# A change to a kernel

A Trainium2 kernel in Tile for eight cores. Each change is traced through the code before it is run; then its result is given, and at the end why.

## The inputs

From the reference program:

~~~python
kernel_name = 'mk_cond_seq_d2_seqx_r4_2fb039'
~~~

The reference program's inputs, by name, type and shape, before any split over the cores:

~~~text
x: bfloat16 [32, 256, 256]
cond_1024: bfloat16 [32, 256]
L0_cond_norm1_w: bfloat16 [256]
L0_cond_film1_w: bfloat16 [256, 512]
L0_cond_film1_b: bfloat16 [512]
L0_cond_q_w: bfloat16 [256, 256]
L0_cond_q_b: bfloat16 [256]
L0_cond_k_w: bfloat16 [256, 256]
L0_cond_k_b: bfloat16 [256]
L0_cond_v_w: bfloat16 [256, 256]
L0_cond_v_b: bfloat16 [256]
L0_cond_proj_w: bfloat16 [256, 256]
L0_cond_proj_b: bfloat16 [256]
L0_cond_norm2_w: bfloat16 [256]
L0_cond_film2_w: bfloat16 [256, 512]
L0_cond_film2_b: bfloat16 [512]
L0_cond_mlp_w1: bfloat16 [256, 1024]
L0_cond_mlp_b1: bfloat16 [1024]
L0_cond_mlp_w2: bfloat16 [1024, 256]
L0_cond_mlp_b2: bfloat16 [256]
L1_cond_w_ada: bfloat16 [256, 1536]
L1_cond_b_ada: bfloat16 [1536]
L1_cond_w_qkv: bfloat16 [256, 768]
L1_cond_w_proj: bfloat16 [256, 256]
L1_cond_b_proj: bfloat16 [256]
L1_cond_w_mlp1: bfloat16 [256, 1024]
L1_cond_b_mlp1: bfloat16 [1024]
L1_cond_w_mlp2: bfloat16 [1024, 256]
L1_cond_b_mlp2: bfloat16 [256]
~~~

## The kernel

This version passes the check below. Parts that the changes do not touch are left out, as marked.

~~~python
from contextlib import ExitStack
from concourse import mybir
from concourse.libnrt import PhysicalAddress
from concourse.masks import make_identity
from concourse.replica_groups import get_dma_mask_from_physical, logical_to_physical_core_id
F32 = mybir.dt.float32
BF = mybir.dt.bfloat16
AF = mybir.ActivationFunctionType
ALU = mybir.AluOpType
AX = mybir.AxisListType
POOL = mybir.EngineType.Pool
NOSYNC = mybir.DependencyInfo(mybir.DependencyClass.NoSync, mybir.DependencyReason.DATA)
NB = 4
T = 256
EPS = 1e-6
def input_shard_spec():
    c = ("core_a", "core_b", "hbm")
    return {"x": (c, None, None), "cond_1024": (c, None)}
LAT = {"T": 190, "A": 190, "V": 150, "P": 150, "D": 0, "S": 0}
SAME = {"T": 0, "A": 140, "V": 100, "P": 60, "S": 0}
TABLE_LOAD = 1283
SCARCE = {"S": 1, "T": 1, "A": 1, "V": 0.8, "P": 0.2}
WARM = 27000.0
COLD = 5400.0
SLACK = 0.05
LIFT = {
    "setup": (0,),
    "l0": (300, -600, -7600, -5300),
    "mlp0": (-7600, -28800),
    "pre": (6400, 2700, 500, -900),
    "attn": (4200, -1600, 0, -700),
    "post": (0, -1700, 0, -400),
    "mlp1": (-4100, -3200, -23000),
    "zs": (-1800, 0, 4900, 6700, -4200),
}
BONUS = {}
class Slot:
    def __init__(self, plan, kind):
        self.plan, self.kind, self.left, self.end, self.bank = plan, kind, 0, 0.0, None
        self.last = {}
    def f32(self):
        b = self.plan.psum[:, self.bank, :]
        return b
    def pair(self):
        return self.plan.psum[:, self.bank : self.bank + 2, :]
    def bf16(self):
        return self.plan.psum[:, self.bank, :].bitcast(BF)
class Op:
    __slots__ = ("opts", "fn", "deps", "users", "slot", "phase", "bonus", "prio", "lift", "gate", "start", "end", "eng", "first", "idx")
class Plan:
    KINDS = {
        "any": [(b,) for b in (4, 5, 6, 7, 0, 1, 2, 3)],
        "up": [(b,) for b in (0, 1, 2, 3)],
        "one": [(b,) for b in (4, 5, 6, 7)],
        "pair": [(0, 1), (2, 3)],
    }
    def __init__(self, psum):
        self.psum, self.ops, self.writer, self.lift = psum, [], {}, 0
    def slot(self, kind):
        return Slot(self, kind)
    def op(self, opts, fn, r=(), w=(), slot=None, phase=None, gate=None, bonus=0, after=()):
        o = Op()
        o.opts = dict(opts) if not isinstance(opts, tuple) else {opts[0]: opts[1]}
        o.fn, o.slot, o.phase, o.lift, o.gate = fn, slot, phase, self.lift, gate
        o.bonus = bonus + (BONUS.get(w[0], 0) if w else 0)
        o.deps = []
        for k in r:
            for d in self.writer[k]:
                if d not in o.deps:
                    o.deps.append(d)
        for d in after:
            if d not in o.deps:
                o.deps.append(d)
        for k in w:
            self.writer.setdefault(k, []).append(o)
        o.users, o.start, o.end, o.eng = [], None, None, None
        o.idx = len(self.ops)
        o.first = False
        if slot is not None:
            if not slot.left:
                o.first = True
            slot.left += 1
        for d in o.deps:
            d.users.append(o)
        self.ops.append(o)
        return o
    def load(self, key, t):
        o = self.op(("D", 0), None, w=(key,))
        o.start = o.end = t
        o.eng = "D"
    def order(self):
        phases, gates, work = {}, {}, {}
        for o in self.ops:
            if o.phase is not None:
                phases[o.phase] = phases.get(o.phase, 0) + 1
                work[o.phase] = work.get(o.phase, TABLE_LOAD) + min(o.opts.values())
            if o.gate is not None:
                gates[o.gate] = gates.get(o.gate, 0) + 1
        for o in reversed(self.ops):
            c = min(o.opts.values())
            rest = max([u.prio + LAT[min(o.opts, key=o.opts.get)] for u in o.users], default=0)
            if o.phase is not None:
                rest = max(rest, sum(w for p, w in work.items() if p > o.phase))
            o.prio = c + o.bonus + rest
        holders = [None] * 8
        holders[7] = Slot(self, "any")
        holders[7].end = WARM
        cur_phase = min(phases)
        free = {"T": 0.0, "A": 0.0, "V": 0.0, "P": 0.0, "S": 0.0}
        waiting = {o: sum(1 for d in o.deps if d.eng is None) for o in self.ops if o.eng is None}
        ready = [o for o, n in waiting.items() if n == 0]
        for o in self.ops:
            o.prio += o.lift
        done = []
        def slot_time(o):
            best = None
            for banks in self.KINDS[o.slot.kind]:
                t = 0.0
                for b in banks:
                    h = holders[b]
                    if h is not None:
                        if h.left:
                            t = None
                            break
                        t = max(t, h.end)
                if t is not None and (best is None or t < best[0]):
                    best = (t, banks)
            return best
        while ready:
            urgent = max(o.prio for o in ready)
            best_by_eng = {}
            for o in ready:
                if o.phase is not None and o.phase > cur_phase:
                    continue
                if o.gate is not None and any(n for g, n in gates.items() if g < o.gate):
                    continue
                sl = None
                if o.first:
                    sl = slot_time(o)
                    if sl is None:
                        continue
                ways = []
                for e, c in o.opts.items():
                    t = free[e]
                    for d in o.deps:
                        t = max(t, d.end + (LAT[d.eng] if d.eng != e else SAME[e]))
                    if sl:
                        t = max(t, sl[0] + 200)
                    if o.slot is not None:
                        for g, end in o.slot.last.items():
                            if g != e:
                                t = max(t, end + LAT[g])
                    if e == "T" and t < COLD:
                        c *= 1.62
                    ways.append((t + c, t, e, c))
                limit = min(ways)[0] + SLACK * (urgent - o.prio)
                _, t, e, c = min((x for x in ways if x[0] <= limit), key=lambda x: (SCARCE[x[2]] * x[3], x[0]))
                key = (max(t, free[e] + 40), -o.prio, o.idx)
                if e not in best_by_eng or key < best_by_eng[e][0]:
                    best_by_eng[e] = (key, o, t, c, sl)
            assert best_by_eng, "no operation can start"
            e = min(best_by_eng, key=lambda x: best_by_eng[x][2])
            _, o, t, c, sl = best_by_eng[e]
            o.start, o.end, o.eng = t, t + c, e
            free[e] = o.end
            if o.phase is not None:
                phases[o.phase] -= 1
                if not phases[o.phase]:
                    later = [p for p in phases if p > cur_phase]
                    if o.phase == cur_phase and later:
                        cur_phase = min(later)
                        sw = Op()
                        sw.start, sw.eng, sw.idx, sw.fn = free["A"], "A", o.idx, self.tables[cur_phase]
                        free["A"] += TABLE_LOAD
                        sw.end = free["A"]
                        done.append(sw)
            if o.gate is not None:
                gates[o.gate] -= 1
            if o.slot is not None:
                if o.first:
                    o.slot.bank = sl[1][0]
                    for b in sl[1]:
                        holders[b] = o.slot
                o.slot.left -= 1
                o.slot.end = max(o.slot.end, o.end)
                o.slot.last[e] = o.end
            done.append(o)
            ready.remove(o)
            for u in o.users:
                waiting[u] -= 1
                if not waiting[u]:
                    ready.append(u)
        assert not any(waiting.values()), "operations left over"
        return sorted(done, key=lambda o: (o.start, o.idx))
    def issue(self, keep_warm):
        busy, dummy = 450.0, 107
        for o in self.order():
            if o.eng == "T":
                if o.start < WARM:
                    keep_warm(int((o.start - busy) / dummy))
                busy, dummy = o.end + 50.0, 100
            o.fn(o.eng)
def act_cost(n, ptrs=0, sbuf=False):
    return 50 + 0.8333 * n + 93 * ptrs + (43 if sbuf else 0)
COPY32 = {"A": 477, "V": 598}
COPY16 = {"V": 331, "A": 477}
MM = 131
def kernel(tc, ins, outs):
    nc = tc.nc
    out = outs[0]
    with ExitStack() as es:
        cst = es.enter_context(tc.sbuf_pool(name="cst", bufs=1))
        act = es.enter_context(tc.sbuf_pool(name="act", bufs=1))
        wk = es.enter_context(tc.sbuf_pool(name="wk", bufs=4))
        wk2 = es.enter_context(tc.sbuf_pool(name="wk2", bufs=1))
        ps = es.enter_context(tc.psum_pool(name="ps", bufs=1))
        psum = ps.tile([128, 8, 512], F32, name="psum")
        pl = Plan(psum)
        ident = cst.tile([128, 128], BF, name="ident")
        xtok = [act.tile([128, 2, 256], BF, name=f"xtok{b}") for b in range(NB)]
        stA = cst.tile([8, 128], BF, name="stA")
        stD = cst.tile([6, 128], BF, name="stD")
        stC = cst.tile([6, 128], BF, name="stC")
        stB = cst.tile([40, 128], BF, name="stB")
        wt = {}
        dma = {"sp": 0.0, "act": 60.0, "pool": 1000.0, "bus": 0.0}
        queue = {"sp": nc.sync, "act": nc.scalar, "pool": nc.gpsimd}
        def start(key, q, out_, in_, nbytes, issue=380):
            queue[q].dma_start(out=out_, in_=in_)
            dma["bus"] = max(dma["bus"], dma[q] + 1030.0) + nbytes / 340.0
            dma[q] += {"act": 730, "pool": 440}.get(q, issue)
            pl.load(key, dma["bus"] + 950)
        def load_x(b, issue=380):
            start(f"x{b}", "sp", xtok[b][:], ins["x"][b].rearrange("(t p) d -> p t d", p=128), 131072, issue)
        def load_w(key, rows, cols, q="sp", issue=380):
            t = cst.tile([128, rows // 128, cols], BF, name=key)
            start(key, q, t[:], ins[key][:, :].rearrange("(k p) n -> p k n", p=128), rows * cols * 2, issue)
            wt[key] = t
        def load_v(st, key, row, n, q):
            name = {id(stB): "stB", id(stC): "stC", id(stD): "stD"}[id(st)]
            start(name, q, st[row : row + n, :], ins[key][:].rearrange("(r c) -> r c", c=128), n * 256)
        nc.scalar.preload_act_table_set("natural_log_exp_and_others")
        load_x(0)
        load_w("L0_cond_k_w", 256, 256, "act")
        load_w("L0_cond_q_w", 256, 256, "sp", 720)
        start("stA", "act", stA[:], ins["cond_1024"][:, :].rearrange("b (f c) -> (b f) c", c=128), 2048)
        load_v(stD, "L0_cond_film1_b", 2, 4, "act")
        load_w("L0_cond_film1_w", 256, 512, "sp", 720)
        load_v(stD, "L0_cond_norm1_w", 0, 2, "pool")
        load_x(1)
        make_identity(nc, ident[:])
        load_v(stC, "L0_cond_q_b", 0, 2, "pool")
        load_v(stC, "L0_cond_v_b", 2, 2, "pool")
        load_v(stC, "L0_cond_proj_b", 4, 2, "pool")
        load_x(2)
        load_x(3)
        load_w("L0_cond_v_w", 256, 256)
        load_w("L0_cond_proj_w", 256, 256)
        load_v(stB, "L0_cond_norm2_w", 0, 2, "sp")
        load_v(stB, "L0_cond_film2_b", 2, 4, "sp")
        load_w("L0_cond_film2_w", 256, 512)
        load_v(stB, "L0_cond_mlp_b1", 6, 8, "sp")
        load_v(stB, "L0_cond_mlp_b2", 14, 2, "sp")
        load_v(stB, "L1_cond_b_ada", 16, 12, "sp")
        load_v(stB, "L1_cond_b_proj", 28, 2, "sp")
        load_v(stB, "L1_cond_b_mlp1", 30, 8, "sp")
        load_v(stB, "L1_cond_b_mlp2", 38, 2, "sp")
        load_w("L0_cond_mlp_w1", 256, 1024)
        load_w("L0_cond_mlp_w2", 1024, 256)
        load_w("L1_cond_w_ada", 256, 1536)
        load_w("L1_cond_w_qkv", 256, 768)
        load_w("L1_cond_w_proj", 256, 256)
        load_w("L1_cond_w_mlp1", 256, 1024)
        load_w("L1_cond_w_mlp2", 1024, 256)
        epst = cst.tile([128, 1], F32, name="epst")
        nc.vector.memset(epst[:], EPS)
        onesm = cst.tile([128, 128], BF, name="onesm")
        nc.vector.memset(onesm[:], 1.0 / 256.0)
        heads = cst.tile([128, 8], F32, name="heads")
        nc.vector.tensor_reduce(heads[:], ident[:].rearrange("p (h c) -> p h c", c=16), axis=AX.X, op=ALU.add)
        zero = cst.tile([128, 1], F32, name="zero")
        nc.vector.memset(zero[:], 0.0)
        one = cst.tile([128, 1], F32, name="one")
        nc.vector.memset(one[:], 1.0)
        mhalf = cst.tile([128, 2], F32, name="mhalf")
        nc.vector.memset(mhalf[:], -0.5)
        vts = []
        for b in range(NB):
            vt = act.tile([128, 2, 16, 17], BF, name=f"vt{b}")
            nc.vector.memset(vt[:, :, :, 16:17], 1.0)
            vts.append(vt)
        pes = [act.tile([128, 2, 2, T], BF, name=f"pe{i}") for i in range(8)]
        ms = cst.tile([128, NB, 2], F32, name="ms")
        rs1 = cst.tile([128, NB, 2], F32, name="rs1")
        vecA = cst.tile([128, 8], F32, name="vecA")
        vecD = cst.tile([128, 6], F32, name="vecD")
        vecC = cst.tile([128, 6], F32, name="vecC")
        condT = cst.tile([128, NB, 2], BF, name="condT")
        vec = cst.tile([128, 40], F32, name="vec")
        qvb = cst.tile([128, 4], BF, name="qvb")
        cbias = cst.tile([128, 4], F32, name="cbias")
        sgm = cst.tile([128, 8], F32, name="sgm")
        siluT = cst.tile([128, NB, 2], BF, name="siluT")
        ada = cst.tile([128, 12, NB], F32, name="ada")
        sh1, sc1, ga1, sh2, sc2, ga2 = (ada[:, 2 * i : 2 * i + 2] for i in range(6))
        gb1 = cst.tile([128, 2, NB], F32, name="gb1")
        gb2 = cst.tile([128, 2, NB], F32, name="gb2")
        st1 = cst.tile([128, 4, NB], F32, name="st1")
        st2 = cst.tile([128, 4, NB], F32, name="st2")
        w2d = {n: cst.tile([128, 2, 256], BF, name=n) for n in ("wqT", "wkT", "wvT", "G", "Wvp")}
        def tiles(name):
            return [act.tile([128, 2, T], BF, name=f"{name}{b}") for b in range(NB)]
        xe, xo, he, ho, qT, ys = (tiles(n) for n in ("xe", "xo", "he", "ho", "qT", "y"))
        kT, zs, zf = xtok, he, ys
        gate_dram = tc.dram_tile([NB, 256], F32, name="gate_dram")
        gate_rows = cst.tile([128, NB, 256], F32, name="gate_rows")
        w2g = [act.tile([128, 8, 256], BF, name=f"w2g{b}") for b in range(NB)]
        recip = cst.tile([128, NB, 2, 2, 8], F32, name="recip")
        clip = cst.tile([128, 128], F32, name="clip")
        mine = cst.tile([128, 1], F32, name="mine")
        every = cst.tile([128, 8, 1], F32, name="every")
        land2 = nc.dram_tensor("land2", [128, 8, NB, 512], BF)
        count = cst.tile([128, 1], BF, name="count")
        onec = cst.tile([128, 1], BF, name="onec")
        nc.vector.memset(onec[:], 1.0)
        bad = cst.tile([1, 1], mybir.dt.int32, name="bad")
        safe = [cst.tile([128, n], d, name=k) for k, n, d in (("skm", T, BF), ("sp", T, BF), ("spT", T, BF), ("smx", 1, F32), ("ssm", 1, F32))]
        safe[2] = safe[2][:].rearrange("p (k t) -> p k t", k=2)
        gs = [act.tile([128, 8, 2, T], BF, name=f"g{i}") for i in range(2)]
        land = [act.tile([128, 7, 2, 256], BF, name=f"land{b}") for b in range(NB)]
        tmp = {}
        def new(name, b, shape=(128, 2, T), dtype=BF):
            t = wk.tile(list(shape), dtype, name=name)
            tmp[name, b] = t
            return t
        def copy(e, o, i):
            if e == "A":
                nc.scalar.activation(o, i, AF.Copy)
            else:
                nc.vector.tensor_copy(o, i)
        def flat(ap):
            return ap.rearrange("p a c -> p (a c)")
        def affine(e, o, i, scale, shift):
            if e == "A":
                nc.scalar.activation(o, i, AF.Identity, bias=shift, scale=scale)
            else:
                (nc.vector if e == "V" else nc.gpsimd).tensor_scalar(o, i, scale, shift, ALU.mult, ALU.add)
        def mm(o, lhsT, rhs, start, stop, **kw):
            nc.tensor.matmul(o, lhsT, rhs, start=start, stop=stop, **kw)
        def linear_fm(s, w, col, h):
            p = s.f32()
            for m in range(2):
                for k in range(2):
                    mm(p[:, m * T : (m + 1) * T], w[:, k, col + m * 128 : col + (m + 1) * 128], h[:, k, :], k == 0, k == 1)
        def linear_tm(s, h, w):
            p = s.f32()
            for t in range(2):
                for k in range(2):
                    mm(p[:, t * 256 : (t + 1) * 256], h[:, k, t * 128 : (t + 1) * 128], w[:, k], k == 0, k == 1)
        def pe_op(cost, fn, r, w, slot=None, **kw):
            return pl.op(("T", cost), lambda e: fn(), r, w, slot, **kw)
        def transpose4(s, src, off=0):
            p = s.bf16()[:, 0:512].rearrange("p (a t) -> p a t", a=2)
            for a in range(2):
                for b in range(2):
                    nc.tensor.transpose(p[:, a, b * 128 : (b + 1) * 128], src[:, b, a * 128 : (a + 1) * 128], ident[:])
        def half16(s):
            return s.bf16()[:, 0:512].rearrange("p (a t) -> p a t", a=2)
        def half32(s):
            return s.f32().rearrange("p (a t) -> p a t", a=2)
        def norm(tag, b, x, xkeys, h, hkey, scale, shift, skeys, center, kind):
            s = pl.slot(kind)
            if center:
                def pair_sum(e):
                    eng = nc.vector if e == "V" else nc.gpsimd
                    eng.tensor_tensor(new("bc", b, (128, T))[:], x[:, 0, :], x[:, 1, :], ALU.add)
                    tmp["ps", b] = tmp["bc", b]
                pl.op({"V": 193, "P": 582}, pair_sum, xkeys, (f"{tag}ps{b}",))
                pe_op(
                    MM, lambda: mm(s.f32()[:, 0:T], onesm[:], tmp["ps", b][:], True, True),
                    (f"{tag}ps{b}",), (f"{tag}mean{b}",), s,
                )
                def sub(e):
                    nc.vector.tensor_tensor(
                        new("xc", b)[:], x[:], s.f32()[:, 0:T].unsqueeze(1).broadcast_to([128, 2, T]), ALU.subtract
                    )
                pl.op({"V": 602}, sub, (f"{tag}mean{b}",), (f"{tag}xc{b}",), s)
                src, ck = (lambda: tmp["xc", b]), (f"{tag}xc{b}",)
            else:
                src, ck = (lambda: x), tuple(xkeys)
            def sq(e):
                a, o = src(), new("sq", b)
                if e == "A":
                    nc.scalar.activation(o[:], a[:], AF.Square)
                else:
                    (nc.vector if e == "V" else nc.gpsimd).tensor_tensor(o[:], a[:], a[:], ALU.mult)
            pl.op({"P": 1107, "V": 335, "A": 520}, sq, ck, (f"{tag}sq{b}",))
            def stat():
                for t in range(2):
                    for k in range(2):
                        mm(
                            s.f32()[:, 256 + t : 257 + t], tmp["sq", b][:, k, t * 128 : (t + 1) * 128], onesm[:, 0:1],
                            k == 0, k == 1,
                        )
            pe_op(100, stat, (f"{tag}sq{b}",), (f"{tag}st{b}",), s)
            def var(e):
                nc.vector.tensor_scalar(new("var", b, (128, 2), F32)[:], s.f32()[:, 256:258], EPS, None, ALU.add)
            pl.op({"V": 67}, var, (f"{tag}st{b}",), (f"{tag}var{b}",), s)
            def rstd(e):
                nc.gpsimd.tensor_tensor(new("rstd", b, (128, 2))[:], tmp["var", b][:], mhalf[:], ALU.pow)
            pl.op({"P": 664}, rstd, (f"{tag}var{b}",), (f"{tag}rs{b}",))
            def spread():
                for t in range(2):
                    mm(
                        s.f32()[:, t * 128 : (t + 1) * 128],
                        tmp["rstd", b][:, t : t + 1].broadcast_to([128, 128]), ident[:], True, True,
                    )
# ... lines 418 to 422 left out
            def scaled(e):
                (nc.vector if e == "V" else nc.gpsimd).tensor_tensor(
                    new("xn", b)[:], src()[:], tmp["bc", b][:].unsqueeze(1).broadcast_to([128, 2, T]), ALU.mult
                )
            pl.op({"V": 335, "P": 1107}, scaled, (f"{tag}bs{b}",) + ck, (f"{tag}xn{b}",))
            for f in range(2):
                def mod(e, f=f):
                    affine(e, h[:, f, :], tmp["xn", b][:, f, :], scale[:, f, b : b + 1], shift[:, f, b : b + 1])
                pl.op({"P": 527, "V": 256, "A": 492}, mod, (f"{tag}xn{b}",) + skeys, (hkey,))
        pl.lift = LIFT["setup"][0]
        def columns(name, st, n, dst):
            s = pl.slot("any")
            pe_op(60, lambda: nc.tensor.transpose(s.bf16()[:, 0:n], st[:], ident[0:n, 0:n]), (name,), (name + "T",), s)
            pl.op({"V": 79}, lambda e: nc.vector.tensor_copy(dst[:], s.bf16()[:, 0:n]), (name + "T",), ("vec" + name,), s)
            return s
        def cond_linear(key, w, src, n, skey):
            s = pl.slot("any")
            def go():
                for m in range(n):
                    for k in range(2):
                        mm(
                            s.f32()[:, m * NB : (m + 1) * NB], w[:, k, m * 128 : (m + 1) * 128], src[:, :, k],
                            k == 0, k == 1,
                        )
            pe_op(50 * n, go, (key, skey), (key + "p",), s)
            return s, lambda: s.f32()[:, 0 : n * NB].rearrange("p (m b) -> p m b", b=NB)
        def film(key, bias, nw, vkey, st, okey):
            s, p = cond_linear(key, wt[key], condT, 4, "condT")
            def go(e):
                nc.vector.tensor_tensor(st[:], p(), bias.unsqueeze(2).broadcast_to([128, 4, NB]), ALU.add)
                nc.vector.scalar_tensor_tensor(
                    st[:, 0:2], st[:, 0:2], 1.0, nw.unsqueeze(2).broadcast_to([128, 2, NB]), ALU.add, ALU.mult
                )
            pl.op({"V": 290}, go, (key + "p", vkey), (okey,), s)
# ... lines 457 to 459 left out
            {"V": 69}, lambda e: nc.vector.tensor_copy(condT[:].rearrange("p b f -> p (b f)"), sA.bf16()[:, 0:8]),
# ... lines 461 to 463 left out
        def transposed(key, name):
            s = pl.slot("any")
            pe_op(264, lambda: transpose4(s, wt[key]), (key,), (name + "p",), s)
            pl.op(COPY16, lambda e: copy(e, w2d[name][:], half16(s)), (name + "p",), (name,), s)
        def merged(a, akey, c, ckey, name, scale):
            s = pl.slot("any")
            def go():
                for i in range(2):
                    for m in range(2):
                        mm(s.f32()[:, i * 256 : (i + 1) * 256], a[:, m, i * 128 : (i + 1) * 128], c[:, m, :], m == 0, m == 1)
            pe_op(4 * MM, go, (akey, ckey), (name + "p",), s)
            def out_(e):
                if e == "A":
                    nc.scalar.activation(flat(w2d[name][:]), s.f32(), AF.Copy, scale=scale)
                else:
                    nc.vector.tensor_scalar(flat(w2d[name][:]), s.f32(), scale, None, ALU.mult)
            pl.op(COPY32, out_, (name + "p",), (name,), s)
        transposed("L0_cond_q_w", "wqT")
        transposed("L0_cond_k_w", "wkT")
        merged(w2d["wqT"], "wqT", w2d["wkT"], "wkT", "G", 1.0 / 16.0)
        transposed("L0_cond_v_w", "wvT")
        merged(w2d["wvT"], "wvT", wt["L0_cond_proj_w"], "L0_cond_proj_w", "Wvp", 1.0)
        columns("stB", stB, 40, vec)
        columns("stC", stC, 6, vecC)
        pl.op({"V": 69}, lambda e: nc.vector.tensor_copy(qvb[:], vecC[:, 0:4]), ("vecstC",), ("qvb",))
        scb = pl.slot("any")
        def cb_mm():
            for j, w in ((0, w2d["wkT"]), (2, wt["L0_cond_proj_w"])):
                for i in range(2):
                    for m in range(2):
                        mm(
                            scb.f32()[:, j + i : j + i + 1], w[:, m, i * 128 : (i + 1) * 128], qvb[:, j + m : j + m + 1],
                            m == 0, m == 1,
                        )
        pe_op(210, cb_mm, ("qvb", "wkT", "L0_cond_proj_w"), ("cbp",), scb)
        def cb_out(e):
            nc.vector.tensor_scalar(cbias[:, 0:2], scb.f32()[:, 0:2], 1.0 / 16.0, None, ALU.mult)
            nc.vector.tensor_tensor(cbias[:, 2:4], scb.f32()[:, 2:4], vecC[:, 4:6], ALU.add)
        pl.op({"V": 150}, cb_out, ("cbp", "vecstC"), ("cbias",), scb)
        film("L0_cond_film2_w", vec[:, 2:6], vec[:, 0:2], "vecstB", st2, "st2")
        pl.op({"V": 70}, lambda e: nc.vector.tensor_scalar(sgm[:], vecA[:, 0:8], -1.0, 80.0, ALU.mult, ALU.min), ("vecstA",), ("sg0",))
        pl.op({"A": 100}, lambda e: nc.scalar.activation(sgm[:], sgm[:], AF.Exp), ("sg0",), ("sg1",), phase=0)
        def silu(e):
            nc.vector.tensor_scalar(sgm[:], sgm[:], 1.0, None, ALU.add)
            nc.vector.reciprocal(sgm[:], sgm[:])
            nc.vector.tensor_tensor(siluT[:].rearrange("p b f -> p (b f)"), sgm[:], vecA[:, 0:8], ALU.mult)
        pl.op({"V": 525}, silu, ("sg1", "vecstA"), ("silu",))
        s_ada, p_ada = cond_linear("L1_cond_w_ada", wt["L1_cond_w_ada"], siluT, 12, "silu")
        def ada_out(e):
            nc.vector.tensor_tensor(ada[:], p_ada(), vec[:, 16:28].unsqueeze(2).broadcast_to([128, 12, NB]), ALU.add)
            for s in (sc1, sc2):
                nc.vector.tensor_scalar(s, s, 1.0, None, ALU.add)
            for g, o, c in ((ga1, gb1, 28), (ga2, gb2, 38)):
                nc.vector.tensor_tensor(o[:], g, vec[:, c : c + 2].unsqueeze(2).broadcast_to([128, 2, NB]), ALU.mult)
        pl.op({"V": 500}, ada_out, ("L1_cond_w_adap", "vecstB"), ("ada",), s_ada)
        def spread_gate(e):
            for f in range(2):
                nc.sync.dma_start(out=gate_dram[:, f * 128 : (f + 1) * 128].rearrange("b p -> p b"), in_=ga2[:, f, :])
            nc.sync.dma_start(
                out=gate_rows[:].rearrange("p b d -> p (b d)"),
                in_=gate_dram.rearrange("b d -> (b d)").partition_broadcast(128),
            )
# ... lines 526 to 528 left out
                def scaled_w2(e, b=b, i=i):
                    (nc.vector if e == "V" else nc.gpsimd).tensor_tensor(
                        w2g[b][:, 2 * i : 2 * i + 2, :], wt["L1_cond_w_mlp2"][:, 2 * i : 2 * i + 2, :],
                        gate_rows[:, b, :].unsqueeze(1).broadcast_to([128, 2, 256]), ALU.mult,
                    )
                pl.op({"P": 1107, "V": 598}, scaled_w2, ("gate", "L1_cond_w_mlp2"), (f"w2g{b}{i}",))
        def l0(b, phase, kind):
            for t in range(2):
                def squares(e, t=t):
                    x, o, acc = xtok[b][:, t, :], new("junk", (b, t), (128, 256))[:], ms[:, b, t : t + 1]
                    if e == "A":
                        nc.scalar.activation(o, x, AF.Square, accum_out=acc)
                    else:
                        nc.vector.scalar_tensor_tensor(o, x, 1.0, x, ALU.mult, ALU.mult, accum_out=acc)
                pl.op({"A": 400, "V": 330}, squares, (f"x{b}",), (f"ms{b}",))
            def rs1_out(e):
                lg = new("lg", b, (128, 2), F32)
                nc.scalar.activation(lg[:], ms[:, b], AF.Ln, bias=epst[:], scale=1.0 / 256.0)
                nc.scalar.activation(rs1[:, b], lg[:], AF.Exp, scale=-0.5)
            pl.op({"A": 425}, rs1_out, (f"ms{b}",), (f"rs1{b}",), phase=0)
            for t in range(2):
                def xnorm(e, t=t):
                    if t == 0:
                        new("xn1", b)
                    (nc.vector if e == "V" else nc.gpsimd).tensor_scalar(
                        tmp["xn1", b][:, t, :], xtok[b][:, t, :], rs1[:, b, t : t + 1], zero[:], ALU.mult, ALU.add
                    )
# ... lines 556 to 570 left out
            def u_out(e):
                u = tmp["u", b] = qT[b]
                if e == "V":
                    nc.vector.tensor_tensor(u[:], half32(su), cbias[:, 0:2].unsqueeze(2).broadcast_to([128, 2, T]), ALU.add)
                else:
                    for f in range(2):
                        nc.scalar.activation(u[:, f, :], half32(su)[:, f, :], AF.Identity, bias=cbias[:, f : f + 1])
# ... lines 578 to 582 left out
            mx, sm = (cst.tile([128, 2], F32, name=f"{n}{b}") for n in ("mx", "sm"))
            for q in range(2):
                sl = pl.slot(kind)
                def logits(q=q, sl=sl):
                    for k in range(2):
                        mm(
                            sl.f32()[:, 0:T], tmp["u", b][:, k, q * 128 : (q + 1) * 128], he[b][:, k, :],
                            k == 0, k == 1,
                        )
                pe_op(2 * MM, logits, (f"u{b}", f"h1{b}"), (f"s{b}{q}",), sl)
                def top(e, q=q, sl=sl):
                    nc.vector.tensor_reduce(mx[:, q : q + 1], sl.f32()[:, 0:T], axis=AX.X, op=ALU.max, negate=True)
                pl.op({"V": 331}, top, (f"s{b}{q}",), (f"mx{b}{q}",), sl)
                def probs(e, q=q, sl=sl):
                    tmp["pr", b] = xe[b]
                    nc.scalar.activation(
                        tmp["pr", b][:, q, :], sl.f32()[:, 0:T], AF.Exp, bias=mx[:, q : q + 1],
                        accum_out=sm[:, q : q + 1],
                    )
# ... lines 602 to 608 left out
                def normalize(e, q=q):
                    (nc.vector if e == "V" else nc.gpsimd).tensor_scalar(
                        tmp["pr", b][:, q, :], tmp["pr", b][:, q, :], sm[:, q : q + 1], zero[:], ALU.mult, ALU.add
                    )
                pl.op({"V": 256, "P": 527}, normalize, (f"r{b}{q}",), (f"pr{b}{q}",))
                def turn(q=q):
                    for k in range(2):
                        nc.tensor.transpose(
                            half16(sp)[:, k, q * 128 : (q + 1) * 128], tmp["pr", b][:, q, k * 128 : (k + 1) * 128], ident[:]
                        )
# ... lines 619 to 621 left out
            def x_in():
                for f in range(2):
                    for t in range(2):
                        mm(
                            half32(so)[:, f, t * 128 : (t + 1) * 128], xtok[b][:, t, f * 128 : (f + 1) * 128], ident[:],
                            f == 0 and t == 0, False, skip_group_check=True,
                        )
            xin = pe_op(264, x_in, (f"x{b}", f"pt{b}0"), (f"xi{b}",), so)
            def pv():
                for f in range(2):
                    for k in range(2):
                        mm(
                            half32(so)[:, f, :], ys[b][:, k, f * 128 : (f + 1) * 128], tmp["pT", b][:, k, :],
                            False, f == 1 and k == 1, skip_group_check=True,
                        )
            pe_op(4 * MM, pv, (f"v{b}", f"pT{b}", f"xi{b}"), (f"o{b}",), so)
            for f in range(2):
                def x1_out(e, f=f):
                    bias = cbias[:, 2 + f : 3 + f]
                    if e == "A":
                        nc.scalar.activation(xo[b][:, f, :], half32(so)[:, f, :], AF.Identity, bias=bias)
                    else:
                        nc.vector.tensor_scalar(xo[b][:, f, :], half32(so)[:, f, :], bias, None, ALU.add)
                pl.op({"A": 356, "V": 392}, x1_out, (f"o{b}", "cbias"), (f"x1{b}",), so)
            norm("n", b, xo[b], (f"x1{b}",), ho[b], f"h2{b}", st2[:, 0:2], st2[:, 2:4], ("st2",), False, kind)
        def mlp(tag, bs, h, hkey, w1key, brow, func, phase, down):
            w1, nb = wt[w1key], len(bs)
            first = None
            per = 2 // nb
            for j in range(8 // per):
                s = pl.slot("up")
                def up(j=j, s=s):
                    for i in range(per):
                        m = per * j + i
                        for x, b in enumerate(bs):
                            for k in range(2):
                                mm(
                                    s.f32()[:, (i + x) * T : (i + x + 1) * T], w1[:, k, m * 128 : (m + 1) * 128],
                                    h[b][:, k, :], k == 0, k == 1,
                                )
# ... lines 662 to 665 left out
                    def gelu(e, i=i, m=m, s=s):
                        o = gs[bs[0] // 2][:, m, bs[0] % 2 : bs[0] % 2 + nb, :].rearrange("p b t -> p (b t)")
                        nc.scalar.activation(
                            o, s.f32()[:, i * T : (i + nb) * T], func, bias=vec[:, brow + m : brow + m + 1]
                        )
# ... lines 671 to 674 left out
                if (j + 1) * per % 2 == 0:
                    ks = ((j + 1) * per - 2, (j + 1) * per - 1)
                    for b in bs:
                        down(b, ks, tuple(f"{tag}g{bs[0]}{k // per}" for k in ks), first)
        def mlp0(bs, phase):
            w2 = wt["L0_cond_mlp_w2"]
            accs = {b: pl.slot("one") for b in bs}
            prev = {b: () for b in bs}
            def down(b, ks, keys, first):
                def go():
                    for k in ks:
                        for f in range(2):
                            mm(
                                accs[b].f32()[:, f * T : (f + 1) * T], w2[:, k, f * 128 : (f + 1) * 128],
                                gs[b // 2][:, k, b % 2, :], k == 0 and f == 0, k == 7 and f == 1, skip_group_check=True,
                            )
                prev[b] = (pe_op(4 * MM, go, keys + ("L0_cond_mlp_w2",), (f"ad{b}{ks[0]}",), accs[b], after=prev[b]),)
            mlp("a", bs, ho, "h2", "L0_cond_mlp_w1", 6, AF.Gelu, phase, down)
            for b in bs:
                for f in range(2):
                    pl.op(
# ... lines 696 to 698 left out
                        ),
                        (f"ad{b}6", f"x1{b}"), (f"x2{b}",), accs[b],
                    )
        wq = wt["L1_cond_w_qkv"]
        def pre(b):
            norm("p", b, xe[b], (f"x2{b}",), he[b], f"h3{b}", sc1, sh1, ("ada",), True, "one")
            sk = pl.slot("one")
# ... lines 706 to 709 left out
            def q_out(e):
                if e == "A":
                    nc.scalar.activation(flat(qT[b][:]), sq.f32(), AF.Copy, scale=1.0 / 16.0)
                else:
                    nc.vector.tensor_scalar(flat(qT[b][:]), sq.f32(), 1.0 / 16.0, None, ALU.mult)
# ... lines 715 to 723 left out
        def attn(b, phase):
            for f in range(2):
                sy = pl.slot("one")
                first = ()
                def yv(sy=sy):
                    return sy.f32()[:, 0:272].rearrange("p (q h c) -> p q h c", q=2, c=17)
                for st in range(4):
                    n = (b * 2 + f) * 4 + st
                    s = pl.slot("pair")
                    for i in range(2):
                        def mask(e, i=i, st=st, f=f):
                            t = wk.tile([128, T], BF, name="km", bufs=24)
                            tmp["km", b, f, 2 * st + i] = t
                            h = 2 * st + i
                            (nc.vector if e == "V" else nc.gpsimd).tensor_scalar(
                                t[:], kT[b][:, f, :], heads[:, h : h + 1], zero[:], ALU.mult, ALU.add
                            )
# ... lines 741 to 744 left out
                    def scores(s=s, st=st, f=f):
                        for i in range(2):
                            for k in range(2):
                                mm(
                                    s.pair()[:, i, k * T : (k + 1) * T],
                                    tmp["km", b, f, 2 * st + i][:, k * 128 : (k + 1) * 128], qT[b][:, f, :], True, True,
                                )
# ... lines 752 to 759 left out
                    def mix(st=st, n=n, yv=yv, f=f):
                        for i in range(2):
                            hl = 2 * st + i
                            for q in range(2):
                                for k in range(2):
                                    mm(
                                        yv()[:, q, hl, :], pes[n % 8][:, i, k, q * 128 : (q + 1) * 128],
                                        vts[b][:, k, 8 * f + hl, :], k == 0, k == 1,
                                    )
# ... lines 769 to 771 left out
                def y_out(e, yv=yv, f=f):
                    rc = recip[:, b, f]
                    nc.vector.reciprocal(rc, yv()[:, :, :, 16])
                    nc.vector.tensor_tensor(
                        ys[b][:, :, f * 128 : (f + 1) * 128].rearrange("p q (h c) -> p q h c", c=16), yv()[:, :, :, 0:16],
                        rc.unsqueeze(3).broadcast_to([128, 2, 8, 16]), ALU.mult,
                    )
                pl.op({"V": 500}, y_out, (f"y{b}{f}",), (f"yn{b}{f}",), sy)
        def residual(tag, b, x, xkey, gb, o):
            for f in range(2):
                def base(e, f=f):
                    if e == "V":
                        nc.vector.tensor_scalar(o[:, f, :], x[:, f, :], gb[:, f, b : b + 1], None, ALU.add)
                    else:
                        nc.gpsimd.tensor_scalar(o[:, f, :], x[:, f, :], one[:], gb[:, f, b : b + 1], ALU.mult, ALU.add)
                pl.op({"P": 527, "V": 196}, base, (xkey, "ada"), (f"{tag}xb{b}{f}",))
        def gated(tag, b, s, key, x, xkey, gate, gb, o, okey):
            residual(tag, b, x, xkey, gb, o)
            for f in range(2):
                pl.op(
                    {"V": 396},
                    lambda e, f=f: nc.vector.scalar_tensor_tensor(
                        o[:, f, :], half32(s)[:, f, :], gate[:, f, b : b + 1], o[:, f, :], ALU.mult, ALU.add
                    ),
                    (key, f"{tag}xb{b}{f}"), (okey,), s,
                )
        def post(b):
            so = pl.slot("one")
            prev = ()
            for f in range(2):
                s = pl.slot("one")
                def tr(f=f, s=s):
                    for q in range(2):
                        nc.tensor.transpose(
                            s.bf16()[:, q * 128 : (q + 1) * 128], ys[b][:, q, f * 128 : (f + 1) * 128], ident[:]
                        )
# ... lines 808 to 812 left out
                def proj(f=f):
                    for m in range(2):
                        mm(
                            so.f32()[:, m * T : (m + 1) * T], wt["L1_cond_w_proj"][:, f, m * 128 : (m + 1) * 128],
                            tmp["yT", (b, f)][:], f == 0 and m == 0, f == 1 and m == 1, skip_group_check=True,
                        )
                prev = (pe_op(2 * MM, proj, (f"yT{b}{f}", "L1_cond_w_proj"), (f"pj{b}{f}",), so, after=prev),)
            gated("c", b, so, f"pj{b}1", xe[b], f"x2{b}", ga1, gb1, xo[b], f"x3{b}")
            norm("q", b, xo[b], (f"x3{b}",), ho[b], f"h4{b}", sc2, sh2, ("ada",), True, "one")
        def mlp1(bs, phase):
            accs = {b: [pl.slot("one") for _ in range(2 if b == NB - 1 else 1)] for b in bs}
            prev = {}
            for b in bs:
                residual("z", b, xo[b], f"x3{b}", gb2, zf[b])
            def tokens(b, i):
                return (0, 1) if len(accs[b]) == 1 else (i,)
            def down(b, ks, keys, first):
                for i, s in enumerate(accs[b]):
                    ts = tokens(b, i)
                    if ks[0] == 0:
                        def start_(s=s, ts=ts):
                            for x, t in enumerate(ts):
                                for f in range(2):
                                    mm(
                                        s.f32()[:, x * 256 + f * 128 : x * 256 + (f + 1) * 128],
                                        zf[b][:, f, t * 128 : (t + 1) * 128], ident[:], x == 0 and f == 0, False,
                                        skip_group_check=True,
                                    )
                        prev[b, i] = pe_op(132 * len(ts), start_, (f"zxb{b}0", f"zxb{b}1"), (f"zi{b}",), s, after=(first,))
                    def go(s=s, ts=ts):
                        for k in ks:
                            for x, t in enumerate(ts):
                                mm(
                                    s.f32()[:, x * 256 : (x + 1) * 256], gs[b // 2][:, k, b % 2, t * 128 : (t + 1) * 128],
                                    w2g[b][:, k, :], False, k == 7 and x == len(ts) - 1, skip_group_check=True,
                                )
# ... lines 849 to 851 left out
                    )
            mlp("b", bs, ho, "h4", "L1_cond_w_mlp1", 30, AF.Gelu_apprx_tanh, phase, down)
            for b in bs:
                for i, s in enumerate(accs[b]):
                    ts = tokens(b, i)
                    def out_(e, s=s, ts=ts, b=b):
                        o = zs[b][:, ts[0] : ts[-1] + 1, :].rearrange("p t d -> p (t d)")
                        copy(e, o, s.f32()[:, 0 : 256 * len(ts)])
                    pl.op(
                        COPY32 if len(ts) == 2 else {"A": 263, "V": 331}, out_, (f"bd{b}6",), (f"zs{b}",), s,
                        bonus=LIFT["zs"][b + i],
                    )
        def check():
            r = recip[:].rearrange("p b f q h -> p (b f q h)")
            def outside(e):
                nc.vector.tensor_scalar(clip[:], r, 1e-30, 1e30, ALU.max, ALU.min)
                nc.vector.tensor_tensor(clip[:], clip[:], r, ALU.not_equal)
                nc.vector.tensor_reduce(mine[:], clip[:], axis=AX.X, op=ALU.max)
            pl.op({"V": 700}, outside, tuple(f"yn{b}{f}" for b in range(NB) for f in range(2)), ("mine",), bonus=6000)
            def share(e):
                n = cc.remote_dma_broadcast_einops(every[:], mine[:], remote_sem=cc.sems[NB], repeat="R p f -> S p R f")
                cc.wait_inc(cc.sems[NB], n, acquire=[every[:]])
            pl.op({"P": 1500}, share, ("mine",), ("every",), bonus=3000)
        def total_bad():
            nc.vector.tensor_reduce(count[:], every[:, :, 0], axis=AX.X, op=ALU.max)
            mm(psum[0:1, 7, 0:1], count[:], onec[:], True, True)
            nc.vector.tensor_copy(bad[:], psum[0:1, 7, 0:1])
            engines = [getattr(mybir.EngineType, n) for n in ("PE", "Activation", "DVE", "Pool", "SP")]
            return nc.values_load(bad[0:1, 0:1], engines=engines, min_val=0, max_val=128)
# ... lines 881 to 901 left out
        def safe_l1():
# ... lines 903 to 908 left out
            for b in range(NB):
                pl, wk = Plan(psum), wk2
                for key in (f"x2{b}", f"yn{b}0", f"yn{b}1", "ada", "vecstB") + tuple(f"w2g{b}{i}" for i in range(4)) + tuple(k for k in wt if k.startswith("L1")):
                    pl.load(key, 0.0)
                post(b)
                mlp1((b,), 3)
                pl.issue(lambda n: None)
            pl, wk = fast, fast_wk
        odst = out[:, :, :].rearrange("(r b) (t p) d -> b p r t d", b=NB, p=128)
        parts = [[(b, 0, 2)] for b in range(NB - 1)] + [[(NB - 1, 0, 1), (NB + 2, 1, 2)]]
        def send(bs):
            for arm in tc.SwitchCoreId([POOL, mybir.EngineType.SP], n=128):
# ... lines 921 to 923 left out
                if rank:
                    to = PhysicalAddress.from_phys(dst, node_id=node)
                    mask = get_dma_mask_from_physical(arm.pa.phys, dst)
                    for b in bs:
                        for sem, t0, t1 in parts[b]:
                            cc.remote_dma(
                                land[b][:, rank - 1, t0:t1], zs[b][:, t0:t1], remote_sem=cc.sems[sem], pid=to.pnc,
                                routing_id=to.rid, dma_engine_mask=mask,
                            )
                else:
# ... lines 934 to 939 left out
                    for b in bs:
                        nc.sync.dma_start(out=odst[b][:, 0], in_=zs[b][:])
                    for b in bs:
                        for sem, t0, t1 in parts[b]:
# ... lines 944 to 946 left out
        def stage(name, i, fn, *args):
            pl.lift = LIFT[name][i]
            fn(*args)
        for b in range(NB):
            stage("l0", b, l0, b, 0, "any")
        stage("mlp0", 0, mlp0, (0, 1), 1)
        stage("mlp0", 1, mlp0, (2, 3), 1)
        for b in range(NB):
            stage("pre", b, pre, b)
            stage("attn", b, attn, b, 2)
            stage("post", b, post, b)
        check()
        stage("mlp1", 0, mlp1, (0, 1), 3)
        pl.op({"P": 4000}, lambda e: send((0, 1)), ("zs0", "zs1"), ("send",), bonus=8000)
        stage("mlp1", 1, mlp1, (2,), 3)
        stage("mlp1", 2, mlp1, (3,), 3)
        pl.tables = [
            lambda e, n=n: nc.scalar.preload_act_table_set(n)
            for n in (None, "gelu_and_others", "exp_and_others", "gelu_apprx_tanh_and_others")
        ]
        with tc.collective(replica_groups=[list(range(8))], sems=NB + 3, shared_outs=[l[:] for l in land] + [every[:], land2[:, :, :, :]]) as cc:
            with tc.manual_schedule():
                def keep_warm(n):
                    for _ in range(n):
                        mm(psum[:, 7, 384:512], onesm[:], onesm[:], True, True)
                pl.issue(keep_warm)
                send((2, 3))
                with tc.If(total_bad() > 0, preferred_fallthrough_block=False):
                    safe_l1()
                    n = 0
                    for b in range(NB):
                        n += cc.remote_dma_broadcast_einops(
                            land2[:, :, b, :], zs[b][:].rearrange("p a c -> p (a c)"), remote_sem=cc.sems[NB + 1],
                            repeat="R p f -> S p R f",
                        )
# ... lines 982 to 986 left out
~~~

## The check

Each version is built for the chip and then run in the instruction-level simulator with its race detector on. The run must end, and the outputs must be finite and agree with the reference within bounds. A version can fail by a data race, a semaphore race, a deadlock, NaN or inf, wrong values, a read of memory that it has not written, or a refusal by the build. The simulator fills memory that was never written with NaN and refuses most reads of bytes that still belong to an earlier tile. Tile gives a tile its slot at its first write; tiles of one tag take their slots in the order in which the code first writes them, while other ready work may be reordered; a deadlock over slots is found when the kernel is built.

## Change 1, to the kernel above

~~~diff
--- before.py
+++ after.py
@@ -19,21 +19,21 @@
 LAT = {"T": 190, "A": 190, "V": 150, "P": 150, "D": 0, "S": 0}
 SAME = {"T": 0, "A": 140, "V": 100, "P": 60, "S": 0}
 TABLE_LOAD = 1283
-SCARCE = {"S": 1, "T": 1, "A": 1, "V": 0.8, "P": 0.2}
+SCARCE = {"S": 1, "T": 1, "A": 1, "V": 0.6, "P": 0.25}
 WARM = 27000.0
 COLD = 5400.0
 SLACK = 0.05
 LIFT = {
-    "setup": (0,),
-    "l0": (300, -600, -7600, -5300),
-    "mlp0": (-7600, -28800),
-    "pre": (6400, 2700, 500, -900),
-    "attn": (4200, -1600, 0, -700),
-    "post": (0, -1700, 0, -400),
-    "mlp1": (-4100, -3200, -23000),
-    "zs": (-1800, 0, 4900, 6700, -4200),
+    "setup": (-1700,),
+    "l0": (1400, -3200, -7900, -5300),
+    "mlp0": (-13300, -18400),
+    "pre": (12200, 900, -100, -900),
+    "attn": (5000, -1400, 0, -700),
+    "post": (0, -1400, 0, 0),
+    "mlp1": (-14200, -8400, -22600),
+    "zs": (0, 0, 0, 6700, 0),
 }
-BONUS = {}
+BONUS = {"L0_cond_k_w": 5000, "L0_cond_mlp_w1": -2100, "L1_cond_w_mlp1": 4600, "ad20": 2300, "ad26": 400, "ad34": 2000, "ag24": -1700, "ag26": -100, "ag27": 1100, "bd06": -1800, "bg02": -600, "bg06": 300, "bg23": -5100, "cxb10": 6100, "kT3": -100, "km18": 1200, "km22": -800, "mx00": -400, "nbs3": 100, "pe17": -600, "pe19": 3000, "pj00": -1000, "psq0": 3900, "pt30": -2200, "pvar0": 300, "pvar1": 3400, "pxc2": -600, "qbc2": 2600, "qrs2": 1300, "qst1": -200, "qvar2": -600, "r31": 1500, "stB": 2200, "stBT": 1000, "stC": 1200, "up0": 1400, "vt0": 600, "w2g10": -700, "w2g22": 2800, "w2g23": -700, "w2g30": 2100, "wp3": 2000, "wqTp": -2800, "x1": 2200, "xn100": 2800, "xn11": -2300, "xn130": -2100, "yn20": -900, "zxb01": -900}
 class Slot:
     def __init__(self, plan, kind):
         self.plan, self.kind, self.left, self.end, self.bank = plan, kind, 0, 0.0, None
@@ -212,7 +212,7 @@
         cst = es.enter_context(tc.sbuf_pool(name="cst", bufs=1))
         act = es.enter_context(tc.sbuf_pool(name="act", bufs=1))
         wk = es.enter_context(tc.sbuf_pool(name="wk", bufs=4))
-        wk2 = es.enter_context(tc.sbuf_pool(name="wk2", bufs=1))
+        wk2 = es.enter_context(tc.sbuf_pool(name="wk2", bufs=2))
         ps = es.enter_context(tc.psum_pool(name="ps", bufs=1))
         psum = ps.tile([128, 8, 512], F32, name="psum")
         pl = Plan(psum)
~~~

### Trace

1. The hunks, in order.
   - `SCARCE`: V goes from 0.8 to 0.6 and P from 0.2 to 0.25. It is read only in the `min(...)` that picks an engine.
   - `LIFT`: new numbers under the same keys and with the same tuple lengths (1, 4, 2, 4, 4, 4, 3, 5).
   - `BONUS`: filled. It is read only in `Plan.op`, keyed by `w[0]`.
   - `wk2`: `bufs` goes from 1 to 2 in SBUF. Its tags are those that `new(...)` makes inside `safe_l1`.
   - No shape, semaphore, key or dependency changes.

2. `SCARCE`. `_, t, e, c = min((x for x in ways if x[0] <= limit), key=...)`. Can the choice land on an illegal engine? The candidates come from `o.opts.items()`. Operations with a P option are `sq` (SBUF `a` to SBUF `o`), `scaled`, `mod`, `mask`, `normalize`, `base`, `scaled_w2` and `pair_sum`, all with SBUF operands. The Trainium skill's PSUM page says that GpSimd cannot touch PSUM. Printed PSUM readers such as `sub`, `var`, `q_out`, `x1_out` and `gated` offer only V or A. Each callback also handles each engine offered, for example `(nc.vector if e == "V" else nc.gpsimd)`. The limit is at least `min(ways)[0]` only if `urgent - o.prio` is not negative. `urgent` is the maximum over ready, so it is not, and the generator is never empty.

3. `LIFT` indices. `stage("mlp1", 2, ...)` reads entry 2 of `(-14200, -8400, -22600)`. The largest zs index is `LIFT["zs"][b + i]` with b=3, i=1, so 4, and the tuple has 5 entries. The setup read is `[0]`. All are in range.

4. `BONUS` lookups. `BONUS.get(w[0], 0)` tolerates unused names. "L0_cond_k_w", "x1" and "stB" name loads, whose `eng` is already "D", so they are not in `waiting`. Their bonus changes only their own `prio`, which no other operation reads, since `rest` comes from users. "stBT", "yn20" and "pj00" name real operations. A bonus cannot move an operation before its dependency: `ready` takes it only when `waiting[u]` is 0, and `t` is at least `d.end`. The return sorts by `(o.start, o.idx)`. A dependent starts at or after its predecessor's end, and every cost is positive, so issue order respects every key.

5. Does the new order expose buffer reuse without a key? The fixed buffers, by hand:
   - `kT = xtok`: `kT` is written after h3, which needs x2, which needs `x1{b}`, which needs `o{b}`, and that needs `xi{b}`, the last token read. Closed.
   - `zs = he`: zs needs `bd{b}6`. h3's q/k/v reads precede attention, x3 and h4. Closed.
   - `xe` holds the probabilities, then x2: x2 needs x1, which needs `o{b}`, which needs `pT{b}`. Closed.
   - `xo` holds x1, then the base written by `residual("c")`: the base needs `x2{b}`, whose writers need `x1{b}` and `ad{b}6`. The norm that read x1 precedes h2, and h2 precedes `ad`. Closed.
   - `zf = ys`: the z base needs `x3{b}`, which needs `pj{b}1`, which follows both transposes that read `ys`. Closed.
   - `gs[0]`: the mlp1 gelus have phase 3 and need h4 of their batch. Half 0 belongs to b=0 and half 1 to b=1. `ad{b}6` gates x2 and so h4, and `after=prev[b]` chains the earlier downs. Closed.
   - `cbias`, `vec` and `sgm` are written through keys that their printed readers name.

6. `pes[n % 8]` is the delicate one. Take n=0 (b=0, f=0, st=0) and n=8 (b=1, f=0, st=0): both use `pes[0]`. If the exp of n=8 were issued before `mix` of n=0, the mix would read b=1's scores. The lines that write `pes` and register their dependencies (752-759, 769-771) are left out. Whether a guard stands there is not printed, and no finding can rest on it. The batch lifts still favour b=0 over b=1: 5000 against -1400, a wider gap than 4200 against -1600.

7. `wk` rotation, 4 slots. Could a fifth tile be written before the first's last reader is issued, so that slots deadlock? For `sq`, the tile of batch b is read by `stat` of that norm, and the same batch's next norm is reached only through it. Four batches give at most 4 live. `bc` in norms with `center` is first the pair sum, consumed by the mean matmul before xc, then the spread, consumed by `scaled`. One is live per batch, so 4. `xn`, `xc`, `var` and `rstd` are alike. `junk` has 8 tiles but no reader, so each is free after its write. `yT` may have two per batch, 8 in the worst case: five live would need several batches copied with no `proj` run. `proj` needs only the copy, the weights, slot `so` and, for f=1, `proj` of f=0 (`after=prev`), so a long pile-up is unlikely. `km` has 24 slots and 64 tiles. Its dependency lines (741-744) are left out, so no bound can be derived, only a residual risk.

8. PSUM banks. Does the changed order let a holder starve another? A slot is given only if `h.left` is 0, and the start is at least `h.end + 200`. Bank 7 stays reserved to `WARM`, and `keep_warm` is called only when `o.start < WARM`, so its writes to columns 384:512 precede any tenant. Starvation question: mlp1 `up` tiles may take banks 0-3 while their gelus await phase 3 and attention still needs a pair. That needs `up` of batches 0 and 1, or `up` of batch 2, ready early. The lift of the first goes from -4100 to -14200 and that of batch 2 from -3200 to -8400, away from the hazard, although "L1_cond_w_mlp1" +4600 is on a load and "bg02" is small. The `gate` argument exists for such a purpose, but its uses are left out. mlp0's second group moves from -28800 to -18400. Its h2 needs l0 of batch 2 or 3, and l0 uses kind "any", so banks 4-6 remain. No cycle can be exhibited.

9. Safe path. `Plan(psum)` inside `safe_l1` uses the same `BONUS`, so names such as "pj00", "bd06", "cxb10" and "zxb01" shift that plan too. With one buffer, copying `yT` for f=1 and then for f=0 before `proj` of f=0 would wait on itself, since `proj` of f=1, which frees the slot, comes after `proj` of f=0 (`after=prev`). Two buffers cover both, since only f=0 and f=1 exist. The other tags have one live tile each: in the centred norm the pair-sum `bc` is consumed before the spread `bc`. The growth in buffers removes an ordering demand rather than adding one.

10. Space, in bytes per partition.
    - `cst`: weights 34816, `w2d` 5120, `gate_rows` 4096, the rest near 5600, together about 49632.
    - `act`: xtok 4096, vt 4352, pes 16384, six sets 24576, w2g 16384, gs 16384, land 28672, together 110848.
    - `wk`: sq, xn, xc and xn1 16384, bc, junk and yT 6144, small ones 384, km 12288, and `pT` if it lives there 4096, together 39296.
    - `wk2` with 2 buffers: sq, xn and xc 6144, bc and yT 2048, var and rstd 128, together 8320.

    The sum is 208096. The Trainium skill's SBUF page gives about 208 KiB usable, 212992, so about 4900 remain. It fits on printed tiles, though hidden tiles could narrow it.

11. Collectives. `send((0, 1))` stays keyed on "zs0" and "zs1" with bonus 8000. Semaphore indices `parts` 0-3, NB, NB+1 and NB+2 fit `sems=NB + 3`. `share` and `send` both run on Pool. If their order changed, it would change identically on all cores, as the plan is deterministic, and their semaphores differ.

12. Weighing. The change retunes a list scheduler that honours all printed keys, and it widens one pool within the space found. The riskiest new access is the second `wk2` buffer used by the reordered safe `yT` copies, closed by the f loop of two and the sum in step 10. The remaining doubt lies in the unseen guards of `pes` and `km` and in bank starvation. The forecast is a pass.

Verdict before the run: it passes the check (chance of passing: 77 in 100).

### Result

The version passed the check.

## Why change 1 passed

A near version deadlocked:

~~~text
concourse.bass_interp.DeadlockException: Deadlock detected!
Tile yT_4289 (needed by I-4290, InstTensorCopy from kernel.py::340) is waiting for a slot of tag 'yT' (without tag= or offset=, a tile's tag is its name) of pool 'wk2' (bufs=1); all of that tag's slots are held by yT_4287.
If the tiles on a line above must be live at the same time, raise bufs= for their tag or give some of them another tag.
Core 0, ins I-4291, InstMatmult from kernel.py::349 deadlocked waiting for instruction I-4290, InstTensorCopy from kernel.py::340 to complete in instruction I-4291
[cut]
~~~

From that version to this one:

~~~diff
--- before.py
+++ after.py
@@ -213,5 +213,5 @@
         act = es.enter_context(tc.sbuf_pool(name="act", bufs=1))
         wk = es.enter_context(tc.sbuf_pool(name="wk", bufs=4))
-        wk2 = es.enter_context(tc.sbuf_pool(name="wk2", bufs=1))
+        wk2 = es.enter_context(tc.sbuf_pool(name="wk2", bufs=2))
         ps = es.enter_context(tc.psum_pool(name="ps", bufs=1))
         psum = ps.tile([128, 8, 512], F32, name="psum")
~~~

The place where this could most easily have broken is `safe_l1`, which sets `pl, wk = Plan(psum), wk2`. `Plan.op` adds `BONUS.get(w[0], 0)` in that plan too, so the new table, for example `"pj00": -1000`, and it, the new `SCARCE` values and the new `LIFT["zs"]` values can reorder the rarely taken path. In `post` each `f` has its own `yT` tile, and `proj` reads `tmp["yT", (b, f)]`. If the copy of f=1 is issued before the copy of f=0, two `yT` tiles must be live at once: `proj` of f=0 comes first (`after=prev`) and needs the second copy, while the first tile is held until `proj` of f=1.

The line that keeps this right is `wk2 = es.enter_context(tc.sbuf_pool(name="wk2", bufs=2))`. The near version has `bufs=1`, and its message says so: `yT_4289`, needed by the copy I-4290, waits for a slot of tag `yT` in pool `wk2`, held by `yT_4287`, while I-4291, a matmul, waits for I-4290. Likely I-4291 is the first matmul of `proj` of f=0 and reads the second `yT` tile, which I-4290 writes, while `yT_4287` is held for `proj` of f=1, which comes after it (`after=prev`). The rule comes from the message: tiles of one tag that must be live together need as many slots. `for f in range(2)` bounds the count at two. The original kernel had one slot and passed, so its old priority tables presumably issued the f=0 copy before the f=1 copy; that order is not printed.

The trace in hindsight. The forecast was right, and step 9 decided it: it named both `yT` copies before the first `proj` and the two slots that cover them. Step 2 is false where it gives its list as the operations with a P option: `rstd`, `share` and the `send` operation are offered only P and are missing, and so is `xnorm`, whose callback takes `nc.gpsimd` when it is not given V. None of them reads PSUM, so its conclusion about PSUM stands. Step 7's "`junk` has 8 tiles but no reader, so each is free after its write" is false in no count: 4 batches by 2. Step 8 is false in "Its h2 needs l0 of batch 2 or 3": `up` of the second group loops over both batches of `(2, 3)` and reads `h[b]` of each, so it needs both. Neither slip touches the cause. Steps 6, 7 and 8 leave `pes`, `km` and bank starvation to left-out lines or likelihood, and step 10's sum leans on hidden tiles and on a guessed place for `pT`. The pass settles that the build found space and no slot cycle, and that the detector met no race in this order; it settles nothing about the chip.

To carry over. When priority tables of a list scheduler change, check every plan that reads them, the fallback path included, and compare each tag's `bufs` with the tiles that can be live together in the new order.
